# A change to a kernel

A Trainium2 kernel in raw Bass. Each change is traced through the code before it is run; then its result is given, and at the end why.

## The inputs

From the reference program:

~~~python
kernel_name = 'mk_dlrm_tower_d1_rec_r8_6dd591'
~~~

The reference program's inputs, by name, type and shape:

~~~text
dense_ctx: float32 [2048, 16]
ids: int32 [2048, 39]
tbl_0: float32 [1000, 16]
tbl_1: float32 [1000, 16]
tbl_2: float32 [1250, 16]
tbl_3: float32 [125000, 16]
tbl_4: float32 [1250, 16]
tbl_5: float32 [1000, 16]
tbl_6: float32 [1250, 16]
tbl_7: float32 [1000, 16]
tbl_8: float32 [12500, 16]
tbl_9: float32 [1000, 16]
tbl_10: float32 [1000, 16]
tbl_11: float32 [1250, 16]
tbl_12: float32 [12500, 16]
tbl_13: float32 [1250, 16]
tbl_14: float32 [1000, 16]
tbl_15: float32 [12500, 16]
tbl_16: float32 [125000, 16]
tbl_17: float32 [125000, 16]
tbl_18: float32 [12500, 16]
tbl_19: float32 [12500, 16]
tbl_20: float32 [125000, 16]
tbl_21: float32 [125000, 16]
tbl_22: float32 [1000, 16]
tbl_23: float32 [12500, 16]
tbl_24: float32 [12500, 16]
tbl_25: float32 [125000, 16]
tbl_26: float32 [125000, 16]
tbl_27: float32 [12500, 16]
tbl_28: float32 [125000, 16]
tbl_29: float32 [1250, 16]
tbl_30: float32 [12500, 16]
tbl_31: float32 [12500, 16]
tbl_32: float32 [1000, 16]
tbl_33: float32 [1000, 16]
tbl_34: float32 [125000, 16]
tbl_35: float32 [12500, 16]
tbl_36: float32 [125000, 16]
tbl_37: float32 [1250, 16]
tbl_38: float32 [125000, 16]
W_top1: float32 [208, 512]
b_top1: float32 [512]
W_top2: float32 [512, 256]
b_top2: float32 [256]
W_top3: float32 [256, 1]
L0_rec_W0: float32 [1521, 128]
L0_rec_W1: float32 [2496, 128]
~~~

## The kernel

This version passes the check below.

~~~python
import concourse.bass as bass
from concourse import mybir
from contextlib import ExitStack
P = 128
B = 2048
F = 39
D = 16
L = 128
H = L // 2
TILES = B // P
HALVES = 2
UNITS = TILES * HALVES
DH = D // HALVES
C = DH * P
BANK = 512
SH = 3
ROWS0 = SH * F
PRODUCTS0 = ((0, 0), (1, 0), (0, 1), (1, 1), (0, 2), (1, 2))
STEPS0 = len(PRODUCTS0) + 1
TURNED = (0, 17)
EXTRA = (63, 72)
HALF_A = ((11, 49), (29, 15))
HALF_B = ((29, 10), (1, 39), (8, 15))
HROWS = P // 2
WRAP = 6
RING = SH * 59 + 1
FQ = 9
STEPS1 = 2 + 2 * FQ
LAYS = 1 + FQ
STEPS = STEPS0 + STEPS1
SPLIT0 = (1, 4)
SPLIT1 = (3, 4, 8, 9, 10, 13, 14)
WHOLE0 = tuple(s for s in range(STEPS0) if s not in SPLIT0)
WHOLE1 = tuple(s for s in range(STEPS1) if s not in SPLIT1)
ORDER0 = SPLIT0 + WHOLE0
AFTER = (0, 2, 4, 6, 8, 10, 12)
NZ = 4
NS = 3
NX = 6
M1, M2 = 512, 256
K1, K2 = M1 // P, M2 // P
CH = B // BANK
DENSE = 16
QUAD = P // 4
FP = mybir.dt.float32
FR = mybir.dt.float32r
U32 = mybir.dt.uint32
ALU = mybir.AluOpType
ACT = mybir.ActivationFunctionType
def turn_before(u):
    return 13 if u == 0 else 3
def lay_parts(n):
    return sum(2 if k % LAYS == 0 else 4 for k in range(n % NX, n + 1, NX))
def at0(u, s):
    return s if u == 0 else STEPS0 + STEPS * (u - 1) + AFTER[s] + 1 + s
def at1(u, s):
    return STEPS0 + STEPS * u + s + (sum(a < s for a in AFTER) if u < UNITS - 1 else 0)
WHOLE_AT = sorted([at0(u, s) for u in range(UNITS) for s in WHOLE0] + [at1(u, s) for u in range(UNITS) for s in WHOLE1])
SPLIT_AT = sorted([at0(u, s) for u in range(UNITS) for s in SPLIT0] + [at1(u, s) for u in range(UNITS) for s in SPLIT1])
WHOLE_NO = {place: n for n, place in enumerate(WHOLE_AT)}
SPLIT_NO = {place: n for n, place in enumerate(SPLIT_AT)}
def tower(nc, ids, tables, ident_in, dense_t, w0_a, w0_b, w1_whole, w1_split, top, top_small, y):
    ctx = ExitStack()
    with ctx:
        def sb(name, shape, dt=FP):
            return ctx.enter_context(nc.sbuf_tensor(name, shape, dt))
        def sem(name):
            return ctx.enter_context(nc.semaphore(name))
        x_rows = nc.dram_tensor("x_rows", [UNITS, RING, C], FP, kind="Internal").ap()
        ident = sb("ident", [P, P])
        ids_all = sb("ids_all", [P, TILES, F], U32)
        emb = [sb(f"emb{n}", [P, (F + WRAP) * D]) for n in range(2)]
        emb_spread = sb("emb_spread", [P, DH, SH * (P // SH + 1)])
        bases = sb("bases", [P, 2 * C])
        x_ring = sb("x_ring", [P, C])
        x_more = sb("x_more", [P, 2 * C])
        half_a = sb("half_a", [P, BANK])
        half_b = sb("half_b", [P, BANK])
        x_lay = sb("x_lay", [P, NX * C])
        x_last = sb("x_last", [P, BANK])
        h_quad = [[sb(f"h_quad{n}_{k}", [P, C]) for k in range(2)] for n in range(2)]
        h_pair = sb("h_pair", [P, C])
        h_half = sb("h_half", [P, BANK])
        z = [sb(f"z{n}", [P, C]) for n in range(NZ)]
        z_split = [sb(f"z_split{n}", [P, C]) for n in range(NS)]
        z_hi = [sb(f"z_hi{n}", [P, C], FR) for n in range(NS)]
        z_lo = [sb(f"z_lo{n}", [P, C], FR) for n in range(NS)]
        r0 = sb("r0", [P, 2 * C])
        r1 = sb("r1", [P, 2 * C])
        w0 = sb("w0", [P, STEPS0, L])
        w0_hi = sb("w0_hi", [P, len(SPLIT0), L], FR)
        w0_lo = sb("w0_lo", [P, len(SPLIT0), L], FR)
        w1 = sb("w1", [P, len(WHOLE1), L])
        w1_hi = sb("w1_hi", [P, len(SPLIT1), L], FR)
        w1_lo = sb("w1_lo", [P, len(SPLIT1), L], FR)
        small = sb("small", [P, K1 + K2 + K2])
        feat_d = sb("feat_d", [P, B])
        feat_c = sb("feat_c", [P, B])
        def half(t, u):
            return t[:, (u % 2) * C:(u % 2 + 1) * C]
        base = [bases[:, c * C:(c + 1) * C] for c in range(2)]
        more = [x_ring[:, :], x_more[:, 0:C], x_more[:, C:2 * C]]
        def lay(u, m):
            n = (LAYS * u + m) % NX
            return x_lay[:, n * C:(n + 1) * C]
        w0_raw_a = r0[:, 0:STEPS0 * L].rearrange("p (s l) -> p s l", s=STEPS0)
        w0_raw_b = r0[:, C:C + STEPS0 * L].rearrange("p (s l) -> p s l", s=STEPS0)
        w1_raw = r1[:, 0:len(SPLIT1) * L].rearrange("p (s l) -> p s l", s=len(SPLIT1))
        wt1c = bases[:, 0:M1]
        wt1d = [bases[:, M1:2 * M1], x_ring[:, 0:M1]]
        wt2 = bases[:, 2 * M1:2 * M1 + K1 * M2].rearrange("p (k n) -> p k n", k=K1)
        hid1 = [t.rearrange("p (k c) -> p k c", k=K1) for t in (x_more[:, :], x_lay[:, 0:2 * C])]
        hid2 = [x_lay[:, n * C:(n + 1) * C].rearrange("p (k c) -> p k c", k=K2) for n in (2, 3)]
        y_row = x_lay[0:1, 4 * C:6 * C]
        b1 = small[:, 0:K1]
        b2 = small[:, K1:K1 + K2]
        wt3 = small[:, K1 + K2:K1 + 2 * K2]
        psA = ctx.enter_context(nc.psum_tensor("psA", [P, 2 * C], FP))
        psB = ctx.enter_context(nc.psum_tensor("psB", [P, 2 * C], FP))
        ids_loaded = sem("ids_loaded")
        ident_loaded = sem("ident_loaded")
        dense_loaded = sem("dense_loaded")
        w0_loaded = sem("w0_loaded")
        w0_made = sem("w0_made")
        w0_hi_made = sem("w0_hi_made")
        w0_lo_made = sem("w0_lo_made")
        w1_loaded = sem("w1_loaded")
        w1_raw_loaded = sem("w1_raw_loaded")
        w1_hi_made = sem("w1_hi_made")
        w1_lo_made = sem("w1_lo_made")
        small_loaded = sem("small_loaded")
        top_loaded = sem("top_loaded")
        gathered = [sem(f"gathered{n}") for n in range(2)]
        wrapped = sem("wrapped")
        spread = sem("spread")
        x_turned = sem("x_turned")
        x_kept = sem("x_kept")
        x_stored = sem("x_stored")
        base_loaded = [sem(f"base{n}_loaded") for n in range(2)]
        more_loaded = [sem(f"more{n}_loaded") for n in range(1, 3)]
        half_a_loaded = sem("half_a_loaded")
        half_b_loaded = sem("half_b_loaded")
        lay_loaded = [sem(f"lay_loaded{n}") for n in range(NX)]
        last_loaded = sem("last_loaded")
        h_pair_made = sem("h_pair_made")
        h_half_made = sem("h_half_made")
        h_quad_made = [sem(f"h_quad_made{n}") for n in range(2)]
        z_made = sem("z_made")
        z_used = sem("z_used")
        z_hi_made = sem("z_hi_made")
        z_lo_made = sem("z_lo_made")
        relu0_done = sem("relu0_done")
        relu1_done = sem("relu1_done")
        sum_step = sem("sum_step")
        sum0_done = sem("sum0_done")
        sum1_done = sem("sum1_done")
        top1_done = sem("top1_done")
        top1_kept = sem("top1_kept")
        top2_done = sem("top2_done")
        top2_kept = sem("top2_kept")
        top3_done = sem("top3_done")
        y_kept = sem("y_kept")
        y_stored = sem("y_stored")
        block = ctx.enter_context(nc.Block())
        @block.sync
        def _(sp):
            def load_base(u, c):
                if u >= 1:
                    sp.wait_ge(z_made, at0(u - 1, 4 + c) + 1)
                first = SH * TURNED[c]
                src = x_rows[u, first:first + ROWS0:SH, :].unsqueeze(1).to_broadcast([F, SH, C])
                sp.dma_start(base[c][0:ROWS0, :], src).then_inc(base_loaded[c], 16)
                sp.dma_start(base[c][ROWS0:P, :], x_rows[u, EXTRA[c]:EXTRA[c] + P - ROWS0, :]).then_inc(base_loaded[c], 16)
            def load_more(u, t):
                if u >= 1:
                    sp.wait_ge(z_made, at0(u - 1, 2 * t + 1) + 1)
                sp.dma_start(more[t], x_rows[u, 3 * SH * t:3 * SH * t + P, :]).then_inc(more_loaded[t - 1], 16)
            def load_halves(u):
                if u >= 1:
                    sp.wait_ge(z_made, at0(u - 1, STEPS0 - 1) + 1)
                for dst, loaded, runs in ((half_a, half_a_loaded, HALF_A), (half_b, half_b_loaded, HALF_B)):
                    p = 0
                    for f, rows in runs:
                        src = x_rows[u, SH * f:SH * (f + rows - 1) + 1:SH, :]
                        for n in range(2):
                            sp.dma_start(dst[n * HROWS + p:n * HROWS + p + rows, :],
                                         src[:, n * BANK:(n + 1) * BANK]).then_inc(loaded, 16)
                        p += rows
            def load_lay(u, m):
                n = LAYS * u + m
                if n >= NX:
                    pu, pm = divmod(n - NX, LAYS)
                    sp.wait_ge(z_made, at1(pu, 2 * pm + 1 if pm else 0) + 1)
                reps = H if m == 0 else QUAD
                for a in range(P // reps):
                    row = SH * (4 * FQ + a) if m == 0 else SH * (4 * (m - 1) + a)
                    src = x_rows[u, row:row + 1, :].to_broadcast([reps, C])
                    sp.dma_start(lay(u, m)[a * reps:(a + 1) * reps, :], src).then_inc(lay_loaded[n % NX], 16)
            def load_last(u):
                if u >= 1:
                    sp.wait_ge(z_made, at1(u - 1, 1) + 1)
                for n in range(2):
                    src = x_rows[u, SH * (F - 1):SH * (F - 1) + 1, n * BANK:(n + 1) * BANK].to_broadcast([H, BANK])
                    sp.dma_start(x_last[n * H:(n + 1) * H, :], src).then_inc(last_loaded, 16)
            def body(u):
                more_follow = 0 < u < UNITS - 2
                load_lay(u, 6)
                if u + 1 < UNITS:
                    load_last(u + 1)
                load_lay(u, 7)
                load_lay(u, 8)
                load_lay(u, 9)
                if u + 1 < UNITS:
                    load_lay(u + 1, 0)
                if more_follow:
                    sp.wait_ge(x_stored, 32 * (u + 2) + 32)
                    load_base(u + 2, 0)
                    load_more(u + 2, 1)
                if u + 1 < UNITS:
                    load_lay(u + 1, 1)
                if more_follow:
                    load_base(u + 2, 1)
                    load_more(u + 2, 2)
                if u + 1 < UNITS:
                    load_lay(u + 1, 2)
                if more_follow:
                    load_halves(u + 2)
                if u + 1 < UNITS:
                    for m in range(3, 6):
                        load_lay(u + 1, m)
                if u == 0:
                    sp.wait_ge(x_stored, 32 * 2 + 32)
                    load_base(2, 0)
                    load_base(2, 1)
                    load_more(2, 1)
                    load_more(2, 2)
                    load_halves(2)
            sp.dma_start(ids_all[:, :, :], ids.bitcast(U32)).then_inc(ids_loaded, 16)
            sp.dma_start(ident[:, :], ident_in).then_inc(ident_loaded, 16)
            sp.dma_start(w0_raw_a, w0_a).then_inc(w0_loaded, 16)
            sp.dma_start(w0_raw_b, w0_b).then_inc(w0_loaded, 16)
            sp.dma_start(w1_raw, w1_split).then_inc(w1_raw_loaded, 16)
            sp.dma_start(w1[:, :, :], w1_whole).then_inc(w1_loaded, 16)
            sp.dma_start(small[:, :], top_small).then_inc(small_loaded, 16)
            sp.dma_start(feat_d[0:H, 0:B // 2], dense_t[0]).then_inc(dense_loaded, 16)
            sp.dma_start(feat_d[H:P, B // 2:B], dense_t[1]).then_inc(dense_loaded, 16)
            sp.wait_ge(x_stored, 32)
            load_base(0, 0)
            load_base(0, 1)
            load_more(0, 1)
            load_more(0, 2)
            load_halves(0)
            load_lay(0, 0)
            load_last(0)
            load_lay(0, 1)
            load_lay(0, 2)
            sp.wait_ge(x_stored, 64)
            load_base(1, 0)
            load_base(1, 1)
            load_more(1, 1)
            load_lay(0, 3)
            load_more(1, 2)
            load_halves(1)
            load_lay(0, 4)
            load_lay(0, 5)
            for u in range(UNITS):
                body(u)
                if u == UNITS - 2:
                    sp.wait_ge(z_made, at0(UNITS - 1, STEPS0 - 1) + 1)
                    sp.dma_start(bases[:, :], top[:, 0:2 * C]).then_inc(top_loaded, 16)
                    sp.dma_start(wt1d[1], top[:, 2 * C:]).then_inc(top_loaded, 16)
            sp.wait_ge(y_kept, CH)
            y_tiles = y.rearrange("(q n b) o -> n o q b", n=2, b=P)
            for n in range(2):
                part = y_row[:, n * (B // 2):(n + 1) * (B // 2)].rearrange("o (q b) -> o q b", b=P)
                sp.dma_start(y_tiles[n], part).then_inc(y_stored, 16)
            sp.wait_ge(y_stored, 32)
        @block.gpsimd
        def _(pool):
            pool.wait_ge(ids_loaded, 16)
            for t in range(TILES):
                if t >= 2:
                    pool.wait_ge(spread, 2 * t - 2)
                for f in range(F):
                    nc.gpsimd.indirect_dma_start(emb[t % 2][:, f * D:(f + 1) * D], None, tables[f],
                                                 bass.IndirectOffsetOnAxis(ids_all[:, t, f:f + 1], 0)).then_inc(gathered[t % 2], 16)
        @block.tensor
        def _(pe):
            def turn_x(u):
                pe.wait_ge(spread, u + 1)
                if u >= 2:
                    pe.wait_ge(relu0_done, u - 1)
                for d in range(DH):
                    last = nc.tensor.transpose(half(psA, u)[:, d * P:(d + 1) * P], emb_spread[:, d, 0:P], ident[:, :])
                last.then_inc(x_turned, 1)
            def product(ps, place, k, w, first, last):
                pe.wait_ge(z_made, place + 1)
                for c in range(C // BANK):
                    cs = slice(c * BANK, (c + 1) * BANK)
                    mm = nc.tensor.matmul(ps[:, cs], w, z[WHOLE_NO[place] % NZ][0:k, cs], start=first, stop=last)
                mm.then_inc(z_used, 1)
            def half_product(ps, place, w, last):
                pe.wait_ge(z_made, place + 1)
                for n in range(2):
                    rows = slice(n * HROWS, (n + 1) * HROWS)
                    mm = nc.tensor.matmul(ps[:, n * BANK:(n + 1) * BANK], w[rows, :],
                                          z[WHOLE_NO[place] % NZ][rows, 0:BANK], start=False, stop=last)
                mm.then_inc(z_used, 1)
            def split_product(ps, place, k, w_hi, w_lo, first, last):
                n = SPLIT_NO[place]
                pe.wait_ge(z_hi_made, n + 1)
                for c in range(C // BANK):
                    cs = slice(c * BANK, (c + 1) * BANK)
                    nc.tensor.matmul(ps[:, cs], w_hi, z_hi[n % NS][0:k, cs], start=first, stop=False)
                for c in range(C // BANK):
                    cs = slice(c * BANK, (c + 1) * BANK)
                    nc.tensor.matmul(ps[:, cs], w_lo, z_hi[n % NS][0:k, cs], start=False, stop=False)
                pe.wait_ge(z_lo_made, n + 1)
                for c in range(C // BANK):
                    cs = slice(c * BANK, (c + 1) * BANK)
                    mm = nc.tensor.matmul(ps[:, cs], w_hi, z_lo[n % NS][0:k, cs], start=False, stop=last)
                mm.then_inc(z_used, 1)
            def step0(u, s):
                if s == 0:
                    pe.wait_ge(x_kept, u + 1)
                if s == STEPS0 - 1:
                    half_product(half(psA, u), at0(u, s), w0[:, ORDER0.index(s), :], True)
                elif s in SPLIT0:
                    n = SPLIT0.index(s)
                    split_product(half(psA, u), at0(u, s), P, w0_hi[:, n, :], w0_lo[:, n, :], s == 0, False)
                else:
                    product(half(psA, u), at0(u, s), P, w0[:, ORDER0.index(s), :], s == 0, False)
            def step1(u, s):
                if s == 0 and u >= 2:
                    pe.wait_ge(relu1_done, u - 1)
                if s == 1:
                    half_product(half(psB, u), at1(u, s), w1[:, WHOLE1.index(s), :], False)
                elif s in SPLIT1:
                    n = SPLIT1.index(s)
                    split_product(half(psB, u), at1(u, s), P, w1_hi[:, n, :], w1_lo[:, n, :], s == 0, s == STEPS1 - 1)
                else:
                    product(half(psB, u), at1(u, s), P, w1[:, WHOLE1.index(s), :], s == 0, s == STEPS1 - 1)
            pe.wait_ge(ident_loaded, 16)
            turn_x(0)
            turn_x(1)
            pe.wait_ge(w0_made, 1)
            pe.wait_ge(w0_lo_made, 1)
            for s in range(STEPS0):
                step0(0, s)
            pe.wait_ge(w1_loaded, 16)
            pe.wait_ge(w1_lo_made, 1)
            for u in range(UNITS):
                for s in range(STEPS1):
                    if s == turn_before(u) and u + 2 < UNITS:
                        turn_x(u + 2)
                    step1(u, s)
                    if s in AFTER and u + 1 < UNITS:
                        step0(u + 1, AFTER.index(s))
            def top1(c):
                cs = slice(c * BANK, (c + 1) * BANK)
                for m in range(K1):
                    if c:
                        pe.wait_ge(top1_kept, (c - 1) * K1 + m + 1)
                    nc.tensor.matmul(psA[:, m * BANK:(m + 1) * BANK], wt1c[:, m * P:(m + 1) * P], feat_c[:, cs],
                                     start=True, stop=False)
                    nc.tensor.matmul(psA[:, m * BANK:(m + 1) * BANK], wt1d[2 * c // CH][:, m * P:(m + 1) * P], feat_d[:, cs],
                                     start=False, stop=True).then_inc(top1_done, 1)
            pe.wait_ge(top_loaded, 32)
            pe.wait_ge(small_loaded, 16)
            pe.wait_ge(dense_loaded, 32)
            pe.wait_ge(relu1_done, UNITS)
            pe.wait_ge(sum0_done, TILES)
            pe.wait_ge(sum1_done, TILES)
            top1(0)
            for c in range(CH):
                if c + 1 < CH:
                    top1(c + 1)
                for m in range(K2):
                    if c:
                        pe.wait_ge(top2_kept, (c - 1) * K2 + m + 1)
                    for k in range(K1):
                        pe.wait_ge(top1_kept, c * K1 + k + 1)
                        mm = nc.tensor.matmul(psB[:, m * BANK:(m + 1) * BANK], wt2[:, k, m * P:(m + 1) * P],
                                              hid1[c % 2][:, k, :], start=(k == 0), stop=(k == K1 - 1))
                    mm.then_inc(top2_done, 1)
                if c:
                    pe.wait_ge(y_kept, c)
                for k in range(K2):
                    pe.wait_ge(top2_kept, c * K2 + k + 1)
                    mm = nc.tensor.matmul(psB[0:1, K2 * BANK:(K2 + 1) * BANK], wt3[:, k:k + 1], hid2[c % 2][:, k, :],
                                          start=(k == 0), stop=(k == K2 - 1))
                mm.then_inc(top3_done, 1)
        @block.scalar
        def _(act):
            def wrap(t):
                act.wait_ge(gathered[t % 2], 16 * F * (t // 2) + 16 * F)
                nc.scalar.activation(emb[t % 2][:, F * D:], emb[t % 2][:, 0:WRAP * D], ACT.Copy).then_inc(wrapped, 1)
            def spread_x(u):
                act.wait_ge(wrapped, u // 2 + 1)
                if u >= 1:
                    act.wait_ge(x_turned, u)
                e = emb[u // 2 % 2][:, :]
                src = bass.AP(e.tensor, e.offset + DH * (u % 2), [list(e.ap[0]), [1, DH], [D, P // SH + 1], [D, SH]])
                dst = emb_spread[:, :, :].rearrange("p d (f b) -> p d f b", b=SH)
                nc.scalar.activation(dst, src, ACT.Copy).then_inc(spread, 1)
            def keep_x(u):
                act.wait_ge(x_turned, u + 1)
                if u >= 1:
                    act.wait_ge(x_stored, 32 * u)
                    act.wait_ge(z_made, at0(u - 1, 1) + 1)
                nc.scalar.activation(x_ring[:, :], half(psA, u), ACT.Copy).then_inc(x_kept, 1)
                act.wait_ge(x_kept, u + 1)
                act.dma_start(x_rows[u, 0:P, :], x_ring[:, :]).then_inc(x_stored, 16)
                act.dma_start(x_rows[u, P:RING, :], x_ring[P - ROWS0:RING - ROWS0, :]).then_inc(x_stored, 16)
            def relu0(u):
                act.wait_ge(z_used, at0(u, STEPS0 - 1) + 1)
                h = half(psA, u)
                if u >= 1:
                    act.wait_ge(z_made, at1(u - 1, 1) + 1)
                for n in range(2):
                    op = nc.scalar.activation(h_pair[n * H:(n + 1) * H, :], h[0:H, :], ACT.Relu)
                op.then_inc(h_pair_made, 1)
                for n in range(2):
                    op = nc.scalar.activation(h_half[n * H:(n + 1) * H, :], h[0:H, n * BANK:(n + 1) * BANK], ACT.Relu)
                op.then_inc(h_half_made, 1)
                if u >= 2:
                    act.wait_ge(z_made, at1(u - 2, STEPS1 - 1) + 1)
                for k in range(2):
                    for n in range(4):
                        op = nc.scalar.activation(h_quad[u % 2][k][n * QUAD:(n + 1) * QUAD, :],
                                                  h[k * QUAD:(k + 1) * QUAD, :], ACT.Relu)
                    op.then_inc(h_quad_made[k], 1)
                if u >= 4:
                    act.wait_ge(sum0_done, u // 4 * 2)
                rows = slice(0, H) if u % 4 >= 2 else slice(H, P)
                nc.scalar.activation(half(r0, u)[rows, :], h[H:P, :], ACT.Relu).then_inc(relu0_done, 1)
            def relu1(u):
                act.wait_ge(z_used, at1(u, STEPS1 - 1) + 1)
                if u >= 2:
                    act.wait_ge(sum1_done, u // 2)
                nc.scalar.activation(half(r1, u), half(psB, u), ACT.Relu).then_inc(relu1_done, 1)
            def high(place, k):
                n = SPLIT_NO[place]
                act.wait_ge(z_made, place + 1)
                if n >= NS:
                    act.wait_ge(z_used, SPLIT_AT[n - NS] + 1)
                nc.scalar.activation(z_hi[n % NS][0:k, :], z_split[n % NS][0:k, :], ACT.Copy).then_inc(z_hi_made, 1)
            def body(u):
                for s in range(STEPS1):
                    if s == turn_before(u) - 2 and u + 2 < UNITS:
                        if u % 2 == 0:
                            wrap(u // 2 + 1)
                        spread_x(u + 2)
                    if s == turn_before(u) + 2 and u + 2 < UNITS:
                        keep_x(u + 2)
                    if s in SPLIT1:
                        high(at1(u, s), P)
                    if s in AFTER and AFTER.index(s) in SPLIT0 and u + 1 < UNITS:
                        high(at0(u + 1, AFTER.index(s)), P)
                    if s == 7 and u >= 1:
                        relu1(u - 1)
                if u + 1 < UNITS:
                    relu0(u + 1)
            act.wait_ge(w0_made, 1)
            nc.scalar.activation(w0_hi[:, :, :], w0[:, 0:len(SPLIT0), :], ACT.Copy).then_inc(w0_hi_made, 1)
            act.wait_ge(w1_raw_loaded, 16)
            nc.scalar.activation(w1_hi[:, :, :], w1_raw, ACT.Copy).then_inc(w1_hi_made, 1)
            wrap(0)
            spread_x(0)
            keep_x(0)
            spread_x(1)
            high(at0(0, SPLIT0[0]), P)
            keep_x(1)
            high(at0(0, SPLIT0[1]), P)
            relu0(0)
            for u in range(UNITS):
                body(u)
            act.wait_ge(w1_lo_made, 1)
            relu1(UNITS - 1)
            def top1_keep(c):
                for m in range(K1):
                    act.wait_ge(top1_done, c * K1 + m + 1)
                    if c >= 2:
                        act.wait_ge(top2_done, (c - 1) * K2)
                    nc.scalar.activation(hid1[c % 2][:, m, :], psA[:, m * BANK:(m + 1) * BANK], ACT.Relu,
                                         bias=b1[:, m:m + 1]).then_inc(top1_kept, 1)
            act.wait_ge(small_loaded, 16)
            top1_keep(0)
            for c in range(CH):
                if c + 1 < CH:
                    top1_keep(c + 1)
                for m in range(K2):
                    act.wait_ge(top2_done, c * K2 + m + 1)
                    if c >= 2:
                        act.wait_ge(top3_done, c - 1)
                    nc.scalar.activation(hid2[c % 2][:, m, :], psB[:, m * BANK:(m + 1) * BANK], ACT.Relu,
                                         bias=b2[:, m:m + 1]).then_inc(top2_kept, 1)
                act.wait_ge(top3_done, c + 1)
                nc.scalar.activation(y_row[:, c * BANK:(c + 1) * BANK], psB[0:1, K2 * BANK:(K2 + 1) * BANK],
                                     ACT.Copy).then_inc(y_kept, 1)
        @block.vector
        def _(dve):
            def make(place, cols, a, b):
                if place in SPLIT_NO:
                    n = SPLIT_NO[place]
                    if n >= NS:
                        dve.wait_ge(z_lo_made, n - NS + 1)
                    out = z_split[n % NS]
                else:
                    n = WHOLE_NO[place]
                    if n >= NZ:
                        dve.wait_ge(z_used, WHOLE_AT[n - NZ] + 1)
                    out = z[n % NZ]
                nc.vector.tensor_tensor(out[:, 0:cols], a[:, 0:cols], b[:, 0:cols], ALU.mult).then_inc(z_made, 1)
            def low(place, k):
                n = SPLIT_NO[place]
                dve.wait_ge(z_hi_made, n + 1)
                if n >= NS:
                    dve.wait_ge(z_used, SPLIT_AT[n - NS] + 1)
                nc.vector.tensor_tensor(z_lo[n % NS][0:k, :], z_split[n % NS][0:k, :], z_hi[n % NS][0:k, :].bitcast(FP),
                                        ALU.subtract).then_inc(z_lo_made, 1)
            def step0(u, s):
                if s == STEPS0 - 1:
                    dve.wait_ge(half_a_loaded, 32 * len(HALF_A) * (u + 1))
                    dve.wait_ge(half_b_loaded, 32 * len(HALF_B) * (u + 1))
                    make(at0(u, s), BANK, half_a, half_b)
                    return
                c, t = PRODUCTS0[s]
                if s == 0:
                    dve.wait_ge(x_kept, u + 1)
                if t == 0:
                    dve.wait_ge(base_loaded[c], 32 * u + 32)
                elif c == 0:
                    dve.wait_ge(more_loaded[t - 1], 16 * u + 16)
                make(at0(u, s), C, base[c], more[t])
            def step1(u, s):
                if s == 1:
                    dve.wait_ge(last_loaded, 32 * u + 32)
                    dve.wait_ge(h_half_made, u + 1)
                    make(at1(u, s), BANK, h_half, x_last)
                    return
                m, k = divmod(s, 2)
                n = LAYS * u + m
                if k == 0:
                    dve.wait_ge(lay_loaded[n % NX], 16 * lay_parts(n))
                if s == 0:
                    dve.wait_ge(h_pair_made, u + 1)
                elif m == 1:
                    dve.wait_ge(h_quad_made[k], u + 1)
                make(at1(u, s), C, h_quad[u % 2][k] if s else h_pair, lay(u, m))
            def low_before(place):
                if place - 1 in SPLIT_NO:
                    low(place - 1, P)
            def sum_over_d(r, n):
                width = C
                for step in range(3):
                    nc.vector.tensor_tensor(r[:, 0:width], r[:, 0:width], r[:, width:2 * width], ALU.add).then_inc(sum_step, 1)
                    dve.wait_ge(sum_step, 3 * n + step + 1)
                    width //= 2
            def add_last(r, rows, feat, t, done):
                col = t % 2 * (B // 2) + t // 2 * P
                nc.vector.tensor_tensor(feat[rows, col:col + P], r[rows, 0:P], r[rows, P:2 * P], ALU.add).then_inc(done, 1)
            def sum0(q):
                dve.wait_ge(relu0_done, 4 * q + 4)
                sum_over_d(r0, 3 * q + 1)
                add_last(r0, slice(H, P), feat_d, 2 * q, sum0_done)
                add_last(r0, slice(0, H), feat_d, 2 * q + 1, sum0_done)
            def sum1(t):
                dve.wait_ge(relu1_done, 2 * t + 2)
                sum_over_d(r1, t + (t + 1) // 2)
                add_last(r1, slice(0, P), feat_c, t, sum1_done)
            def body(u):
                for s in range(STEPS1):
                    step1(u, s)
                    low_before(at1(u, s))
                    if s in AFTER and u + 1 < UNITS:
                        step0(u + 1, AFTER.index(s))
                        low_before(at0(u + 1, AFTER.index(s)))
                    if s == STEPS1 - 2 and u % 2 == 0 and u >= 2:
                        sum1(u // 2 - 1)
                    if s == STEPS1 - 2 and u % 4 == 3:
                        sum0(u // 4)
            dve.wait_ge(w0_loaded, 32)
            nc.vector.tensor_tensor(w0[:, :, :], w0_raw_a, w0_raw_b, ALU.add).then_inc(w0_made, 1)
            dve.wait_ge(w0_hi_made, 1)
            nc.vector.tensor_tensor(w0_lo[:, :, :], w0[:, 0:len(SPLIT0), :], w0_hi[:, :, :].bitcast(FP),
                                    ALU.subtract).then_inc(w0_lo_made, 1)
            dve.wait_ge(w1_hi_made, 1)
            nc.vector.tensor_tensor(w1_lo[:, :, :], w1_raw, w1_hi[:, :, :].bitcast(FP),
                                    ALU.subtract).then_inc(w1_lo_made, 1)
            for s in range(STEPS0):
                step0(0, s)
                low_before(at0(0, s))
            for u in range(UNITS):
                body(u)
            sum1(TILES - 1)
def kernel(**inputs):
    import numpy as np
    import concourse.bacc as bacc
    from concourse.bass_utils import run_bass_kernel_spmd
    nc = bacc.Bacc("TRN2", target_bir_lowering=False, num_devices=1)
    arrays = {}
    def given(name, value=None):
        a = np.ascontiguousarray(inputs[name] if value is None else value)
        arrays[f"in_{name}"] = a
        return nc.dram_tensor(f"in_{name}", a.shape, mybir.dt.from_np(a.dtype), kind="ExternalInput").ap()
    ids = np.asarray(inputs["ids"]).reshape(TILES, P, F).transpose(1, 0, 2)
    dense = np.zeros((2, H, B // 2), np.float32)
    dense[:, 0:DENSE] = np.asarray(inputs["dense_ctx"]).reshape(TILES // 2, 2, P, DENSE).transpose(1, 3, 0, 2).reshape(2, DENSE, B // 2)
    W0 = np.asarray(inputs["L0_rec_W0"])
    def ring(r):
        return (r // SH + r % SH) % F if r < ROWS0 else (r - ROWS0) // SH % F + (r - ROWS0) % SH
    def rows(s):
        if s == STEPS0 - 1:
            one = [(f + n) % F for f, k in HALF_A for n in range(k)]
            two = [(f + n) % F for f, k in HALF_B for n in range(k)]
            return one, two
        c, t = PRODUCTS0[s]
        one = [(p // SH + TURNED[c]) % F if p < ROWS0 else ring(EXTRA[c] + p - ROWS0) % F for p in range(P)]
        two = [ring(3 * SH * t + p) % F for p in range(P)]
        return one, two
    w0_a = np.zeros((P, STEPS0, L), np.float32)
    w0_b = np.zeros((P, STEPS0, L), np.float32)
    covered = set()
    for s in range(STEPS0):
        for p, (one, two) in enumerate(zip(*rows(s))):
            pair = (min(one, two), max(one, two))
            if pair not in covered:
                covered.add(pair)
                for q in ((p,) if s < STEPS0 - 1 else (p, p + HROWS)):
                    w0_a[q, ORDER0.index(s)] = W0[one * F + two]
                    if one != two:
                        w0_b[q, ORDER0.index(s)] = W0[two * F + one]
    assert len(covered) == F * (F + 1) // 2
    W1 = np.asarray(inputs["L0_rec_W1"])
    w1 = np.zeros((P, STEPS1, L), np.float32)
    for s in range(STEPS1):
        for p in range(P):
            if s < 2:
                f, h = 4 * FQ + (p // H if s == 0 else 2), p % H
            else:
                f, h = 4 * (s // 2 - 1) + p // QUAD, QUAD * (s % 2) + p % QUAD
            w1[p, s] = W1[f * H + h]
    W_top1 = np.asarray(inputs["W_top1"])
    top = np.zeros((P, 2 * C + M1), np.float32)
    top[:, 0:M1] = W_top1[H:H + L]
    top[0:DENSE, M1:2 * M1] = W_top1[H + L:]
    top[H:P, M1:2 * M1] = W_top1[0:H]
    top[:, 2 * M1:2 * C] = np.asarray(inputs["W_top2"]).reshape(K1, P, M2).transpose(1, 0, 2).reshape(P, K1 * M2)
    top[0:H, 2 * C:] = W_top1[0:H]
    top[H:H + DENSE, 2 * C:] = W_top1[H + L:]
    small = np.concatenate([np.asarray(inputs["b_top1"]).reshape(K1, P).T, np.asarray(inputs["b_top2"]).reshape(K2, P).T,
                            np.asarray(inputs["W_top3"]).reshape(K2, P).T], axis=1)
    y = nc.dram_tensor("out_y", (B, 1), FP, kind="ExternalOutput").ap()
    tower(nc, given("ids", ids), [given(f"tbl_{f}") for f in range(F)], given("ident", np.eye(P, dtype=np.float32)),
          given("dense", dense), given("w0_a", w0_a), given("w0_b", w0_b), given("w1_whole", w1[:, WHOLE1, :]),
          given("w1_split", w1[:, SPLIT1, :]), given("top", top), given("top_small", small), y)
    r = run_bass_kernel_spmd(nc, [arrays], core_ids=[0])
    return r.results[0]["out_y"]
~~~

## The check

Each version is built for the chip and then run in the instruction-level simulator with its race detector on. The run must end, and the outputs must be finite and agree with the reference within bounds. A version can fail by a data race, a semaphore race, a deadlock, NaN or inf, wrong values, a read of memory that it has not written, or a refusal by the build. The simulator fills memory that was never written with NaN and refuses most reads of bytes that still belong to an earlier tile.

## Change 1, to the kernel above

~~~diff
--- before.py
+++ after.py
@@ -34,6 +34,7 @@
 WHOLE1 = tuple(s for s in range(STEPS1) if s not in SPLIT1)
 ORDER0 = SPLIT0 + WHOLE0
 AFTER = (0, 2, 4, 6, 8, 10, 12)
+LATE_AFTER = (6, 8, 10, 12, 14, 16, 17)
 NZ = 4
 NS = 3
 NX = 6
@@ -48,13 +49,15 @@
 ALU = mybir.AluOpType
 ACT = mybir.ActivationFunctionType
 def turn_before(u):
-    return 13 if u == 0 else 3
+    return 18 if u == 0 else 3
+def after(u):
+    return LATE_AFTER if u == 1 else AFTER
 def lay_parts(n):
     return sum(2 if k % LAYS == 0 else 4 for k in range(n % NX, n + 1, NX))
 def at0(u, s):
-    return s if u == 0 else STEPS0 + STEPS * (u - 1) + AFTER[s] + 1 + s
+    return s if u == 0 else STEPS0 + STEPS * (u - 1) + after(u - 1)[s] + 1 + s
 def at1(u, s):
-    return STEPS0 + STEPS * u + s + (sum(a < s for a in AFTER) if u < UNITS - 1 else 0)
+    return STEPS0 + STEPS * u + s + (sum(a < s for a in after(u)) if u < UNITS - 1 else 0)
 WHOLE_AT = sorted([at0(u, s) for u in range(UNITS) for s in WHOLE0] + [at1(u, s) for u in range(UNITS) for s in WHOLE1])
 SPLIT_AT = sorted([at0(u, s) for u in range(UNITS) for s in SPLIT0] + [at1(u, s) for u in range(UNITS) for s in SPLIT1])
 WHOLE_NO = {place: n for n, place in enumerate(WHOLE_AT)}
@@ -100,6 +103,9 @@
             return t[:, (u % 2) * C:(u % 2 + 1) * C]
         base = [bases[:, c * C:(c + 1) * C] for c in range(2)]
         more = [x_ring[:, :], x_more[:, 0:C], x_more[:, C:2 * C]]
+        def base_spread(c):
+            n = c * DH * SH * (P // SH + 1)
+            return x_lay[:, n:n + DH * SH * (P // SH + 1)].rearrange("p (d r) -> p d r", d=DH)
         def lay(u, m):
             n = (LAYS * u + m) % NX
             return x_lay[:, n * C:(n + 1) * C]
@@ -134,6 +140,9 @@
         wrapped = sem("wrapped")
         spread = sem("spread")
         x_turned = sem("x_turned")
+        base_spread_made = sem("base_spread_made")
+        base_turned = sem("base_turned")
+        base_made = [sem(f"base{n}_made") for n in range(2)]
         x_kept = sem("x_kept")
         x_stored = sem("x_stored")
         base_loaded = [sem(f"base{n}_loaded") for n in range(2)]
@@ -245,11 +254,10 @@
             sp.dma_start(feat_d[0:H, 0:B // 2], dense_t[0]).then_inc(dense_loaded, 16)
             sp.dma_start(feat_d[H:P, B // 2:B], dense_t[1]).then_inc(dense_loaded, 16)
             sp.wait_ge(x_stored, 32)
-            load_base(0, 0)
-            load_base(0, 1)
             load_more(0, 1)
             load_more(0, 2)
             load_halves(0)
+            sp.wait_ge(base_turned, 2)
             load_lay(0, 0)
             load_last(0)
             load_lay(0, 1)
@@ -281,6 +289,8 @@
             for t in range(TILES):
                 if t >= 2:
                     pool.wait_ge(spread, 2 * t - 2)
+                if t == 2:
+                    pool.wait_ge(base_spread_made, 2)
                 for f in range(F):
                     nc.gpsimd.indirect_dma_start(emb[t % 2][:, f * D:(f + 1) * D], None, tables[f],
                                                  bass.IndirectOffsetOnAxis(ids_all[:, t, f:f + 1], 0)).then_inc(gathered[t % 2], 16)
@@ -342,6 +352,11 @@
                     product(half(psB, u), at1(u, s), P, w1[:, WHOLE1.index(s), :], s == 0, s == STEPS1 - 1)
             pe.wait_ge(ident_loaded, 16)
             turn_x(0)
+            for c in range(2):
+                pe.wait_ge(base_spread_made, c + 1)
+                for d in range(DH):
+                    last = nc.tensor.transpose(half(psB, c)[:, d * P:(d + 1) * P], base_spread(c)[:, d, 0:P], ident[:, :])
+                last.then_inc(base_turned, 1)
             turn_x(1)
             pe.wait_ge(w0_made, 1)
             pe.wait_ge(w0_lo_made, 1)
@@ -354,8 +369,8 @@
                     if s == turn_before(u) and u + 2 < UNITS:
                         turn_x(u + 2)
                     step1(u, s)
-                    if s in AFTER and u + 1 < UNITS:
-                        step0(u + 1, AFTER.index(s))
+                    if s in after(u) and u + 1 < UNITS:
+                        step0(u + 1, after(u).index(s))
             def top1(c):
                 cs = slice(c * BANK, (c + 1) * BANK)
                 for m in range(K1):
@@ -412,7 +427,7 @@
                 act.wait_ge(x_kept, u + 1)
                 act.dma_start(x_rows[u, 0:P, :], x_ring[:, :]).then_inc(x_stored, 16)
                 act.dma_start(x_rows[u, P:RING, :], x_ring[P - ROWS0:RING - ROWS0, :]).then_inc(x_stored, 16)
-            def relu0(u):
+            def relu0_first(u):
                 act.wait_ge(z_used, at0(u, STEPS0 - 1) + 1)
                 h = half(psA, u)
                 if u >= 1:
@@ -423,17 +438,18 @@
                 for n in range(2):
                     op = nc.scalar.activation(h_half[n * H:(n + 1) * H, :], h[0:H, n * BANK:(n + 1) * BANK], ACT.Relu)
                 op.then_inc(h_half_made, 1)
-                if u >= 2:
+            def relu0_quad(u, k):
+                if u >= 2 and k == 0:
                     act.wait_ge(z_made, at1(u - 2, STEPS1 - 1) + 1)
-                for k in range(2):
-                    for n in range(4):
-                        op = nc.scalar.activation(h_quad[u % 2][k][n * QUAD:(n + 1) * QUAD, :],
-                                                  h[k * QUAD:(k + 1) * QUAD, :], ACT.Relu)
-                    op.then_inc(h_quad_made[k], 1)
+                for n in range(4):
+                    op = nc.scalar.activation(h_quad[u % 2][k][n * QUAD:(n + 1) * QUAD, :],
+                                              half(psA, u)[k * QUAD:(k + 1) * QUAD, :], ACT.Relu)
+                op.then_inc(h_quad_made[k], 1)
+            def relu0_direct(u):
                 if u >= 4:
                     act.wait_ge(sum0_done, u // 4 * 2)
                 rows = slice(0, H) if u % 4 >= 2 else slice(H, P)
-                nc.scalar.activation(half(r0, u)[rows, :], h[H:P, :], ACT.Relu).then_inc(relu0_done, 1)
+                nc.scalar.activation(half(r0, u)[rows, :], half(psA, u)[H:P, :], ACT.Relu).then_inc(relu0_done, 1)
             def relu1(u):
                 act.wait_ge(z_used, at1(u, STEPS1 - 1) + 1)
                 if u >= 2:
@@ -447,20 +463,28 @@
                 nc.scalar.activation(z_hi[n % NS][0:k, :], z_split[n % NS][0:k, :], ACT.Copy).then_inc(z_hi_made, 1)
             def body(u):
                 for s in range(STEPS1):
-                    if s == turn_before(u) - 2 and u + 2 < UNITS:
+                    if s == turn_before(u) - 2 and 0 < u < UNITS - 2:
                         if u % 2 == 0:
                             wrap(u // 2 + 1)
                         spread_x(u + 2)
-                    if s == turn_before(u) + 2 and u + 2 < UNITS:
+                    if s == turn_before(u) + 2 and 0 < u < UNITS - 2:
                         keep_x(u + 2)
                     if s in SPLIT1:
                         high(at1(u, s), P)
-                    if s in AFTER and AFTER.index(s) in SPLIT0 and u + 1 < UNITS:
-                        high(at0(u + 1, AFTER.index(s)), P)
+                    if s in after(u) and after(u).index(s) in SPLIT0 and u + 1 < UNITS:
+                        high(at0(u + 1, after(u).index(s)), P)
                     if s == 7 and u >= 1:
                         relu1(u - 1)
                 if u + 1 < UNITS:
-                    relu0(u + 1)
+                    relu0_first(u + 1)
+                    if u == 0:
+                        wrap(1)
+                        spread_x(2)
+                    relu0_quad(u + 1, 0)
+                    if u == 0:
+                        keep_x(2)
+                    relu0_quad(u + 1, 1)
+                    relu0_direct(u + 1)
             act.wait_ge(w0_made, 1)
             nc.scalar.activation(w0_hi[:, :, :], w0[:, 0:len(SPLIT0), :], ACT.Copy).then_inc(w0_hi_made, 1)
             act.wait_ge(w1_raw_loaded, 16)
@@ -469,10 +493,14 @@
             spread_x(0)
             keep_x(0)
             spread_x(1)
+            act.wait_ge(base_turned, 2)
+            nc.scalar.activation(base[1], half(psB, 1), ACT.Copy).then_inc(base_made[1], 1)
             high(at0(0, SPLIT0[0]), P)
             keep_x(1)
             high(at0(0, SPLIT0[1]), P)
-            relu0(0)
+            relu0_first(0)
+            relu0_quad(0, 1)
+            relu0_direct(0)
             for u in range(UNITS):
                 body(u)
             act.wait_ge(w1_lo_made, 1)
@@ -529,7 +557,10 @@
                 if s == 0:
                     dve.wait_ge(x_kept, u + 1)
                 if t == 0:
-                    dve.wait_ge(base_loaded[c], 32 * u + 32)
+                    if u == 0:
+                        dve.wait_ge(base_made[c], 1)
+                    else:
+                        dve.wait_ge(base_loaded[c], 32 * u)
                 elif c == 0:
                     dve.wait_ge(more_loaded[t - 1], 16 * u + 16)
                 make(at0(u, s), C, base[c], more[t])
@@ -569,13 +600,20 @@
                 dve.wait_ge(relu1_done, 2 * t + 2)
                 sum_over_d(r1, t + (t + 1) // 2)
                 add_last(r1, slice(0, P), feat_c, t, sum1_done)
+            def first_quad():
+                for n in range(4):
+                    op = nc.vector.tensor_copy(h_quad[0][0][n * QUAD:(n + 1) * QUAD, :],
+                                               h_pair[n % 2 * H:n % 2 * H + QUAD, :])
+                op.then_inc(h_quad_made[0], 1)
             def body(u):
                 for s in range(STEPS1):
+                    if u == 0 and s == 2:
+                        first_quad()
                     step1(u, s)
                     low_before(at1(u, s))
-                    if s in AFTER and u + 1 < UNITS:
-                        step0(u + 1, AFTER.index(s))
-                        low_before(at0(u + 1, AFTER.index(s)))
+                    if s in after(u) and u + 1 < UNITS:
+                        step0(u + 1, after(u).index(s))
+                        low_before(at0(u + 1, after(u).index(s)))
                     if s == STEPS1 - 2 and u % 2 == 0 and u >= 2:
                         sum1(u // 2 - 1)
                     if s == STEPS1 - 2 and u % 4 == 3:
@@ -588,6 +626,23 @@
             dve.wait_ge(w1_hi_made, 1)
             nc.vector.tensor_tensor(w1_lo[:, :, :], w1_raw, w1_hi[:, :, :].bitcast(FP),
                                     ALU.subtract).then_inc(w1_lo_made, 1)
+            def spread_base(c):
+                e = emb[0][:, :]
+                out = base_spread(c)
+                turned = TURNED[c]
+                for first, f, count in ((0, turned, F - turned), (F - turned, 0, turned)):
+                    if count:
+                        src = bass.AP(e.tensor, e.offset + D * f, [list(e.ap[0]), [1, DH], [D, count], [0, SH]])
+                        dst = out[:, :, SH * first:SH * (first + count)].rearrange("p d (f b) -> p d f b", b=SH)
+                        nc.vector.tensor_copy(dst, src)
+                src = bass.AP(e.tensor, e.offset + D * (EXTRA[c] // SH), [list(e.ap[0]), [1, DH], [D, 4], [D, SH]])
+                dst = out[:, :, ROWS0:].rearrange("p d (f b) -> p d f b", b=SH)
+                nc.vector.tensor_copy(dst, src).then_inc(base_spread_made, 1)
+            dve.wait_ge(gathered[0], 16 * F)
+            spread_base(0)
+            spread_base(1)
+            dve.wait_ge(base_turned, 1)
+            nc.vector.tensor_copy(base[0], half(psB, 0)).then_inc(base_made[0], 1)
             for s in range(STEPS0):
                 step0(0, s)
                 low_before(at0(0, s))
~~~

### Trace

1. The diff, hunk by hunk.
- `LATE_AFTER`, `after(u)`, `turn_before(0)` 13→18: unit 2's layer-0 places move inside body(1); `at0`/`at1` follow.
- `base_spread(c)`: a view of `x_lay`, columns 1032c to 1032c+1031.
- New semaphores `base_spread_made`, `base_turned`, `base_made[2]`.
- SP drops `load_base(0, *)` and adds a wait on `base_turned` before the lay loads. Pool waits `base_spread_made` 2 at t=2.
- PE adds 16 transposes into both halves of `psB`, between `turn_x(0)` and `turn_x(1)`.
- ACT splits relu0 into three functions, moves wrap(1), spread_x(2), keep_x(2) behind body(0)'s loop, and copies base[1].
- DVE gets `first_quad`, `spread_base`, the base[0] copy, and `base_loaded` counts lower by 32.

2. Place numbering. STEPS0=7, STEPS1=20, STEPS=27. For u=1: at1(1,6)=34+6=40, at0(2,0)=34+6+1=41, at1(1,7)=34+7+1=42. Near the end: at1(1,16)=55, at0(2,5)=56, at1(1,17)=57, at0(2,6)=58, at1(1,18)=59, at1(1,19)=60; at1(2,0)=61. Places are unique and contiguous. PE, DVE and ACT all use `after(u)` in their loops, so the numbers match program order.

3. Contents of `spread_base`. For c=0 one copy covers 39 fields ×3 = 117 columns; the second has count 0. For c=1 it is 22 fields from 17, then 17 fields from 0: rows p hold (p//3+17)%39, as `rows()` states. The last copy starts at field 21 or 24, with [D,4],[D,3] giving 12 columns 117..128, field 21+j//3+j%3, equal to `ring(63+j)`. The largest field is 24+3+2=29, below 39, so the wrap columns ACT writes are not read. Offset has no DH term, which is right for unit 0. Each access has partition plus three free dims, the form the ACT spread already uses; a step of 0 on a source is a plain repeated read.

4. Who orders emb[0] and `gathered[0]`? DVE waits `gathered[0], 16 * F`. Could tile 2's gather increments or writes race with it? `pool.wait_ge(base_spread_made, 2)` holds tile 2 until both spreads are complete, which also puts its increments after the DVE wait.

5. `x_lay` reuse. `base_spread` covers columns 0..2063, lay slots 0 to 2. The first lay loads stand behind `sp.wait_ge(base_turned, 2)`; the count reaches 2 on the last transpose, and matmuls complete in program order by the Trainium skill's TensorE page. All lay loads of slots 0 to 5 come later on SP. Columns 0..127 of each d, read by PE, were all written.

6. `psB`. Half 0 is read by DVE after `base_turned` 1 while PE writes half 1: banks 4-5 against 6-7, if psA holds 0-3; the PSUM page puts collisions at bank × quadrant, so distinct banks are clean. ACT reads half 1 after 2. Later PE writes psB half 0 in step1(0,0): it waits z_made 8, and DVE reached z_made 1 only after `base_made[0]`, z_made 2 only after `base_made[1]`. So both reads are finished. `start=True` on s=0 clears the transposes' bits.

7. Base buffers. The first DVE read follows `dve.wait_ge(base_made[c], 1)`, including the same-engine base[0] copy. load_base(1,c) waits z_made at0(0,4+c)+1, downstream of that. Its two DMAs bring 32, and unit 1 waits `32 * u`=32, unit 2 waits 64: correct after the removal.

8. Start-up cycle? ACT: w0_hi, w1_hi, wrap(0), spread_x(0), keep_x(0), spread_x(1), then base_turned 2. PE after turn_x(0) needs base_spread_made, from DVE, which needs only w0_hi, w1_hi and gathers. DVE then waits base_turned 1. PE's turn_x(1) needs spread 2, issued by ACT before its new wait. No ring.

9. `first_quad`. It copies h_pair rows 0:32 or 64:96, both h[0:32], to four quadrants; one SBUF input each, so no two-input quadrant case arises. step1(0,0) has waited h_pair_made. step1(0,2) waits `h_quad_made[0]` 1, so the read after write is fenced. Does relu0_first(1) overwrite h_pair too early? Its wait z_made at1(0,1)+1 does not cover first_quad, since that comes after step1(0,1). But it first waits z_used at0(1,6)+1, whose z_made DVE posts after s=12. Closed. The same chain orders ACT's second increment of `h_quad_made[0]` behind DVE's wait for 1.

10. relu0 split. relu0_quad(u,1) has no wait of its own, yet ACT passed the k=0 wait just before it for u≥2. Unit 0 calls k=1 only; u<2 needs none. turn_x(2) rewrites psA half 0 after relu0_done 1, posted after all of unit 0's ACT reads; first_quad reads SBUF.

11. The move in body(0). PE waits at s=18 for spread 3. ACT reaches wrap(1) after relu0_first(1), needing z_used at0(1,6)+1, posted by PE after s=12. No SPLIT1 index exceeds 14, so ACT owes nothing for 15..17. keep_x(2) then needs x_turned 3, x_stored 64 and z_made at0(1,1)+1: all reachable. relu0_quad(1,1) follows before DVE's step1(1,3).

12. Body(1), the tightest. keep_x(3) at s=5 blocks ACT until z_made at0(2,1)+1, made after step1(1,8). Does DVE need ACT's high(at1(1,8)) for it? make(at1(1,8)) needs low of at1(0,14); make(at0(2,1)) needs low of at1(1,3), whose high ran at s=3. low(at1(1,8)) is called only after make(at0(2,1)). Whole-slot waits reach back four wholes, all before PE's step1(1,8). turn_x(3) needs spread 4, issued at ACT s=1. step0(2,0) needs x_kept 3 and base_loaded 64; SP's body(0) tail loads them after x_stored 96 from keep_x(2). No ring here.

13. SP in body(1). Lays 1,6..9 and 2,0 wait up to at1(1,9); x_stored 128 follows keep_x(3). load_base(3,0) waits at0(2,4) after s=14, load_halves(3) at0(2,6) after s=17. DVE already has lays 6..9, more and halves for unit 2, so it runs to the end of body(1). Lays 2,1 to 2,5 come late but only body(2) wants them.

14. Later units keep AFTER; keep_x(4) waits at0(3,1) after s=2. The last unit's body has no step0. `0 < u < UNITS - 2` equals the old bound apart from u=0. Sums and the top are untouched.

15. Nothing remains open. The riskiest new access is first_quad's read of h_pair, closed by `act.wait_ge(z_used, at0(u, STEPS0 - 1) + 1)`; next is ACT's early block in keep_x(3), closed by `low_before` coming after `step0`. The forecast is a pass.

Verdict before the run: it passes the check (chance of passing: 88 in 100).

### Result

The version passed the check. It also gave the right result on a Trainium2 chip.

## Why change 1 passed

A near version failed with a data race:

~~~text
PsumBankConflict: PSUM bank conflict (core 0): Activation READ(psA) and the earlier DVE READ(psA) both use PSUM bank 0, partitions 0-31, and nothing orders them: the earlier instruction is DVE instruction #22 and engine Activation is only synchronized with DVE instructions through #18.
Prior Instruction I-10808 : DVE TensorScalarPtr out=[dt.float32@h_quad0_0_set+98304:[[1024, 32], [1, 1024]]] in=[dt.float32@psA_set:[[2048, 32], [1, 1024]], 0] op0=AluOpType.max reverse0=False op1=AluOpType.bypass reverse1=False apply_transpose=False is_tensor_scalar_addr=False is_scalar_tensor_tensor=False is_tensor_tensor_scan=False negate_second_output=False  update:S[h_quad_made0]++1
[cut]
~~~

From that version to this one:

~~~diff
--- before.py
+++ after.py
@@ -290,4 +290,6 @@
                 if t >= 2:
                     pool.wait_ge(spread, 2 * t - 2)
+                if t == 2:
+                    pool.wait_ge(base_spread_made, 2)
                 for f in range(F):
                     nc.gpsimd.indirect_dma_start(emb[t % 2][:, f * D:(f + 1) * D], None, tables[f],
@@ -599,6 +601,13 @@
                 sum_over_d(r1, t + (t + 1) // 2)
                 add_last(r1, slice(0, P), feat_c, t, sum1_done)
+            def first_quad():
+                for n in range(4):
+                    op = nc.vector.tensor_copy(h_quad[0][0][n * QUAD:(n + 1) * QUAD, :],
+                                               h_pair[n % 2 * H:n % 2 * H + QUAD, :])
+                op.then_inc(h_quad_made[0], 1)
             def body(u):
                 for s in range(STEPS1):
+                    if u == 0 and s == 2:
+                        first_quad()
                     step1(u, s)
                     low_before(at1(u, s))
@@ -638,8 +647,4 @@
                 step0(0, s)
                 low_before(at0(0, s))
-            dve.wait_ge(z_used, at0(0, STEPS0 - 1) + 1)
-            for n in range(4):
-                op = nc.vector.tensor_scalar_max(h_quad[0][0][n * QUAD:(n + 1) * QUAD, :], half(psA, 0)[0:QUAD, :], 0.0)
-            op.then_inc(h_quad_made[0], 1)
             for u in range(UNITS):
                 body(u)
~~~

The easiest place to break was unit 0's first quad, which this change moves from ACT to DVE. In the near version DVE ran `tensor_scalar_max` on `half(psA, 0)[0:QUAD, :]` after `z_used` reached `at0(0, STEPS0 - 1) + 1`. ACT's `relu0_first(0)` waits for the same value and reads `h[0:H, :]`. Nothing ordered the two.

The message shows that: bank 0, partitions 0-31, with DVE #22 as the earlier read. Its output offset 98304 is partition 96, so it is the n=3 copy. The ACT instruction is not printed; `relu0_first(0)` is likely, since `relu0_quad(0, 1)` and `relu0_direct(0)` read other partitions.

The deciding rule is the Trainium skill's PSUM page: two engines may not access one bank × quadrant at the same time, two reads included, and such readers mostly get wrong data.

Here `first_quad` reads `h_pair` in SBUF, already through Relu. It runs at s == 2, after `dve.wait_ge(h_pair_made, u + 1)` in step1(0,0). Step1(0,2) then waits for `h_quad_made[0]`. ACT's rewrite of `h_pair` for unit 1 waits for z_used at at0(1,6)+1, which depends on DVE work placed after `first_quad`.

The trace in hindsight. The forecast was right. Steps 9 and 10 decided it: `h_pair` holds h[0:32] at rows 0 and 64, the fences on both sides of the copy hold, and "first_quad reads SBUF" removes the DVE read of psA. The trace did not spell out the PSUM conflict that this avoids.

One false phrase: step 8, "which needs only w0_hi, w1_hi and gathers". DVE also waits `dve.wait_ge(w0_loaded, 32)`; the DMAs that meet it stand earlier on SP, so no ring follows.

The places 40 to 61, columns 0..2063, z_made 8 and the three-back split waits recount correctly. The pass settles the doubts about a ring at keep_x(3) and legality of the zero-step source. Step 6's "if psA holds 0-3" was an assumption; the message places psA in bank 0.

To carry over. When PSUM evacuation is shared between ScalarE and VectorE, check whether both read the same bank and 32-partition quadrant behind one common wait; a copy taken from the SBUF result must be ordered after that result is written, as here by the wait on `h_pair_made`, and finish before its next rewrite.
